# Moving the window and local-row DMAs of the first phase from the SP queue to the ACT queue, and a chunk-major one-hot layout with twinned tags in the second phase

A Trainium2 kernel in raw Bass, reviewed for correctness before it was run.

## The reference

~~~python
import numpy as np
import jax
import jax.numpy as jnp
def _softmax(x, axis=-1):
    return jax.nn.softmax(x, axis=axis)
def _gelu(x):
    return jax.nn.gelu(x, approximate=True)
def _silu(x):
    return jax.nn.silu(x)
def _sigmoid(x):
    return jax.nn.sigmoid(x)
def _layernorm(x, axis=-1, eps=1e-05):
    m = jnp.mean(x, axis=axis, keepdims=True)
    v = jnp.var(x, axis=axis, keepdims=True)
    return (x - m) / jnp.sqrt(v + eps)
def _scatter_add(tgt, idx, src, axis=0):
    return tgt.at[idx].add(src)
def _segment_sum(src, seg, n):
    return jax.ops.segment_sum(src, seg, n)
kernel_name = 'mk_gnn_resnorm_d1_gnn_r8_f53b0b'
def setup_inputs(seed: int=0):
    np.random.seed(seed)
    _w = jnp.asarray
    def _rec_inputs():
        import jax
        import jax.numpy as jnp
        _gk = jax.random.key(seed)
        x = -0.0001006 + 1 * jax.random.normal(jax.random.fold_in(_gk, 1), (6250, 96), jnp.float32)
        src = jax.random.randint(jax.random.fold_in(_gk, 2), (200000,), 0, 6250, jnp.int32)
        dst = jnp.minimum((6250 * jax.random.uniform(jax.random.fold_in(_gk, 3), (200000,)) ** 2.0).astype(jnp.int32), 49999)
        _o = jnp.argsort(dst, stable=True)
        src = src[_o]
        dst = dst[_o]
        return (x, src, dst)
    x, src, dst = _rec_inputs()
    def _L0_gnn_setup():
        import jax, jax.numpy as jnp
        import numpy as np
        N_NODES = 6250
        N_EDGES = 100000
        D_MODEL = 96
        HEADS = 4
        key = jax.random.key(seed)
        ks = jax.random.split(key, 6)
        scale = 1.0 / np.sqrt(D_MODEL)
        return {'embeds': jax.random.normal(ks[0], (N_NODES, D_MODEL), dtype=jnp.float32), 'qW': jax.random.normal(ks[1], (D_MODEL, D_MODEL), dtype=jnp.float32) * scale, 'kW': jax.random.normal(ks[2], (D_MODEL, D_MODEL), dtype=jnp.float32) * scale, 'vW': jax.random.normal(ks[3], (D_MODEL, D_MODEL), dtype=jnp.float32) * scale, 'rows': jax.random.randint(ks[4], (N_EDGES,), 0, N_NODES, dtype=jnp.int32), 'cols': jax.random.randint(ks[5], (N_EDGES,), 0, N_NODES, dtype=jnp.int32)}
    _L0_gnn_all = _L0_gnn_setup()
    _L0_gnn_in = {k: v for k, v in _L0_gnn_all.items() if k in ('qW', 'kW', 'vW')}
    del _L0_gnn_all
    return {'x': x, 'src': src, 'dst': dst, 'L0_gnn_qW': _L0_gnn_in['qW'], 'L0_gnn_kW': _L0_gnn_in['kW'], 'L0_gnn_vW': _L0_gnn_in['vW']}
def reference(x, src, dst, L0_gnn_qW, L0_gnn_kW, L0_gnn_vW):
    import jax
    import jax.numpy as jnp
    def _L0_gnn_ref(embeds, qW, kW, vW, rows, cols):
        import jax, jax.numpy as jnp
        import numpy as np
        N_NODES = 6250
        N_EDGES = 100000
        D_MODEL = 96
        HEADS = 4
        nvar, d = embeds.shape
        dh = d // HEADS
        e = rows.shape[0]
        q = (embeds[rows] @ qW).reshape(e, HEADS, dh)
        k = (embeds[cols] @ kW).reshape(e, HEADS, dh)
        v = (embeds[cols] @ vW).reshape(e, HEADS, dh)
        scores = jnp.clip(jnp.einsum('ehd,ehd->eh', q, k), -10.0, 10.0)
        exp_s = jnp.exp(scores)
        norms = jax.ops.segment_sum(exp_s, rows, num_segments=nvar)[rows]
        w = exp_s / (norms + 1e-08)
        res = jax.ops.segment_sum(w[:, :, None] * v, rows, num_segments=nvar).reshape(nvar, d)
        return embeds + res
    x = _layernorm(x + _L0_gnn_ref(x, L0_gnn_qW, L0_gnn_kW, L0_gnn_vW, src, dst), axis=-1)
    return x
_drawn_inputs = setup_inputs
def setup_inputs(seed=0):
    import zlib
    import numpy as np
    out = dict(_drawn_inputs(seed))
    spreads = {}
    factors = {}
    for name, (base, spread) in spreads.items():
        noise = np.random.default_rng([zlib.crc32(name.encode()), seed]).standard_normal(out[name].shape)
        drawn = base * np.exp(spread * noise) if base else spread * noise
        out[name] = jnp.asarray(drawn.astype(out[name].dtype))
    for name, factor in factors.items():
        out[name] = (out[name] * factor).astype(out[name].dtype)
    return out
~~~

## The kernel before

This version passed the check below.

Parts that the change does not touch are left out, as marked.

~~~python
from contextlib import ExitStack
import concourse.bass as bass
from concourse import mybir
ALU = mybir.AluOpType
ACT = mybir.ActivationFunctionType
AX = mybir.AxisListType
F32 = mybir.dt.float32
BF16 = mybir.dt.bfloat16
F16 = mybir.dt.float16
I32 = mybir.dt.int32
U32 = mybir.dt.uint32
P = 128
HEADS = 4
CLIP = 10.0
EPS_W = 1e-8
EPS_LN = 1e-5
COLS = 14
QUAD = 2
RUN = 4
RB = 4
NCH = RB * RUN
HC = 2
KPART = 4
TSLOT = 4
WROW = 196
TAG = 192
BLK = 4
PAIR = 2
CH = BLK * PAIR
SBI = 8
HOTS = 4
HOTF = 8
MSGS = 4
LQ = 3
LA = 7
GSEM = 2
PSEM = 4
HI, LO = 7, 8
HG = 16
PB = 1
UP = 64
RUN_BITS, P_BITS = 2, 7
FAR = 1 << 20
def gnn_program(nc, x, src, dst, wq, wk, wv, out):
    N, D = x.shape
    E = src.shape[0]
    DH = D // HEADS
    NT = -(-N // P)
    NB = NT + 1
    FULL_NT = N // P
    NREST = N - FULL_NT * P
    NTAB = (NT + 1) * P
    EIT = COLS * P
    ITERS = -(-E // EIT)
    EDGE_ROWS = 96
    EREST = E - (ITERS - 1) * EIT
    NG = ITERS
    NQ = NG // QUAD
    HB = COLS // HC
    GH = QUAD * HB
    KPARTS = NCH // KPART
    RUNS = RB * P
    MOST_RUNS = (E + (RUN - 1) * NT * NG) // RUN
    NPAIR = -(-(MOST_RUNS // P + NT) // PAIR)
    NBLK = NPAIR * PAIR
    FULL = MOST_RUNS // P
    NBATCH = NG // HG
    PIECES = NBATCH // PB
    HROWS = HI * HG
    TT = UP + NB
    JS = -(-NPAIR // SBI)
    PER_J = SBI * PAIR
    HALF_J = PER_J // 2
    ALIGN = 4
    FRONT = LA * PAIR
    assert all((FRONT + HALF_J - lag * PAIR) % ALIGN == 0 for lag in (LQ, LA)) and HALF_J % ALIGN == 0
    SORTED = NBLK * P
    AW = D + HEADS
    NV = 2
    TW = NV * NCH
    SPREAD_BITS, TAG_BITS = 10, 8
    ROUND = 1.5 * 2.0 ** 23
    TI = FULL_NT // TSLOT
    assert TI % 2 == 0
    HALF = TSLOT // 2
    XRING = 3
    CLEAR_STEPS = 10
    CLEARS = 4
# ... lines 89 to 93 left out
    CUTS = (0, 15, 29, 41, NT)
    CHUNKS = list(zip(CUTS, CUTS[1:]))
    DIVIDED = (2, 3)
    kv3 = nc.dram_tensor("kv3_table", (NTAB, 3 * 2 * D), BF16).ap()
    rows_dram = nc.dram_tensor("sorted_rows", (SORTED, RUN * WROW), F32).ap()
    local_dram = nc.dram_tensor("sorted_local", (2, QUAD * NCH, P), F16).ap()
    with ExitStack() as ctx:
        def sb(name, shape, dt):
            return ctx.enter_context(nc.sbuf_tensor(name, shape, dt))
        def sem(name):
            return ctx.enter_context(nc.semaphore(name))
# ... lines 105 to 109 left out
        ident_b = sb("ident_b", [P, P], BF16)
        ident_h = sb("ident_h", [P, P], F16)
        below_h = sb("below_h", [P, P], F16)
        below2_h = sb("below2_h", [P, 2, UP], F16)
        ones_h = sb("ones_h", [P, 8], F16)
        one_row = sb("one_row", [P, NG], F32)
        node_col = sb("node_col", [P, 1], F32)
        far_col = sb("far_col", [P, 1], F32)
        node_row = sb("node_row", [P, P, HC], F16)
        node1_row = sb("node1_row", [P, P, CH], BF16)
        tile_row = sb("tile_row", [P, NB, HC], F16)
        ch_row = sb("ch_row", [P, NCH, HC], F16)
        run_row = sb("run_row", [P, RUNS], F16)
        blk_row = sb("blk_row", [P, NBLK], F16)
        pad_rows = sb("pad_rows", [P, RUN * WROW], F32)
        q3 = sb("q3", [P, NB, 3, D], BF16)
        acc = sb("acc", [P, NB, AW], F32)
        cols_work = sb("cols_work", [P, 6, NG * COLS // 2], F32)
        def columns(n):
# ... lines 129 to 139 left out
        WORK = 28360
# ... lines 141 to 160 left out
        MOVE_END = at
# ... lines 162 to 181 left out
        ONEHOTS_END = at
# ... lines 183 to 240 left out
        jump_c, at = share(at, [1], F32)
        total_i, at = share(at, [2], I32)
        base_c, at = share(at, [1], F32)
        end_c, at = share(at, [1], F32)
        ended, at = share(at, [FULL], F16)
        tile_f, at = share(at, [FULL], F32)
        live_f, at = share(at, [FULL], F32)
        assert at <= 3 * EIT
        blk, at = share(0, [SBI, PAIR, BLK, WROW], F32)
        tags, at = share(at, [SBI, CH], BF16)
        hot, at = share(at, [HOTS, P, CH], BF16)
        hot_f, at = share(at, [HOTF, CH, P], F32)
        hot_T, at = share(at, [2, CH, P], BF16)
        qk, at = share(at, [CH, D], F32)
        score, at = share(at, [SBI, CH * HEADS], F32)
        clipped, at = share(at, [SBI, CH, HEADS], F32)
        msg, at = share(at, [MSGS, CH, AW], F32)
        sq_all, at = share(0, [NT, D], F32)
        inv, at = share(at, [NT, HEADS], F32)
        stat, at = share(at, [5, NT], F32)
        def ps(name, words):
            return ctx.enter_context(nc.psum_tensor(name, [P, words], F32))
# ... lines 263 to 369 left out
        NCONST = 44
        RANK_STEPS = 9
# ... lines 372 to 393 left out
        def second_phase(eng, emit):
# ... lines 395 to 399 left out
            emit(JS, drain=True)
        def counts(eng, n, per, low):
            return {i: times(eng, n, per, i) for i in range(low, per + 1)
                    if not (isinstance(n, int) and n * per + i <= 0)}
        def group_done(eng, by, u, at, back=0):
            if (i := u // GSEM + 1 - back * G2) in at:
                eng.wait_ge(by[u % GSEM], at[i])
# ... lines 407 to 420 left out
        def moved_out(eng, u, c, p):
            if not (isinstance(c, int) and c < 2):
                eng.wait_ge(scattered[p][u], times(eng, c, 8 * RB, -8 * RB * p))
        def all_moved(eng):
            for u in range(QUAD):
                for p in range(2):
                    eng.wait_ge(scattered[p][u], 8 * RB * NQ)
        def words(eng, regs, table, at, most):
            eng.reg_load(regs, table[0:1, bass.ds(at, len(regs))])
            return [eng.snap(r, min_val=0, max_val=most) for r in regs]
        def tiles_of(eng, regs, j, lag, half):
            at = times(eng, j, PER_J, FRONT - lag * PAIR + half * HALF_J)
            eng.reg_load(regs[half * HALF_J:(half + 1) * HALF_J], tile_i[0:1, bass.ds(at, HALF_J)])
# ... lines 434 to 436 left out
        TARGETS_AT = {2: (0, 1), 3: (2, 3)}
        BASES_AT = 3
        PIECES_AT = {4: (0, 1), 5: (2, 3), 6: (4, 5), 7: (6,)}
# ... lines 440 to 445 left out
        STAT_INV = 1
        STAT_MEAN, STAT_VAR = (2, 3, 5, 7), (4, 6, 8, 9)
        n = [hi - lo for lo, hi in CHUNKS]
        SQUARES = (n[0], n[0] + n[1], n[0] + n[1] + 1 + n[2], NT + 2)
        ROOTS = (n[0] + n[1] + 1, n[0] + n[1] + n[2] + 2, NT + 3, NT + 4)
# ... lines 451 to 456 left out
        def _(pool):
            pool.memset(ident_f[:], 0.0).then_inc(consts, 1)
            pool.memset(ident_b[:], 0.0).then_inc(consts, 1)
            pool.memset(ident_h[:], 0.0).then_inc(consts, 1)
            pool.memset(below_h[:], 1.0).then_inc(consts, 1)
# ... lines 462 to 482 left out
                                   pattern=[[0, 1]], channel_multiplier=1).then_inc(consts, 1)
            pool.affine_select(out=step3[:], in_=step3[:], compare_op=ALU.is_ge, fill=1.0, base=P - 3,
                               pattern=[[0, NG], [P, 3]], channel_multiplier=-1).then_inc(consts, 1)
            for held, pattern, start, by in (
                    (in_row, [[0, RB], [1, P]], 0, 0), (of_row, [[P, RB], [0, P]], 0, 0),
                    (place_i[:, 0:1], [[0, 1]], 0, 1), (spread_h, [[-1, LO], [0, 2], [1, UP]], 0, 0),
                    (group_h, [[0, LO], [1, HG]], 0, 0), (low_row, [[1, LO], [0, HG * COLS]], 0, 0),
                    (high_row, [[LO, HI], [0, HG * COLS]], 0, 0),
                    (node_col[:], [[0, 1]], 0, 1), (node_row[:], [[1, P], [0, HC]], 0, 0),
                    (node1_row[:], [[1, P], [0, CH]], 1, 0), (tile_row[:], [[1, NB], [0, HC]], 0, 0),
                    (ch_row[:], [[1, NCH], [0, HC]], 0, 0), (run_row[:], [[1, RUNS]], 0, 0),
                    (blk_row[:], [[1, NBLK]], 0, 0)):
                pool.iota(held, pattern, base=start, channel_multiplier=by,
                          allow_small_or_imprecise_dtypes=True).then_inc(consts, 1)
            pool.memset(ones_f[:], 1.0).then_inc(consts, 1)
            pool.memset(ones_h[:], 1.0).then_inc(consts, 1)
            pool.memset(one_row[:], 1.0).then_inc(consts, 1)
            pool.memset(last3, 0.0).then_inc(consts, 1)
            pool.memset(zeros_b, 0.0).then_inc(consts, 1)
            pool.memset(q3[:, FULL_NT:NB], 0.0).then_inc(consts, 1)
            pool.memset(slot0[:], 0.0).then_inc(consts, 1)
            pool.memset(stair, 0.0).then_inc(consts, 1)
# ... lines 505 to 509 left out
            pool.memset(tile_i[:, FRONT + FULL + NT:], NT).then_inc(later_consts, 1)
            pool.iota(start_i[:, FULL:FULL + NT], [[1, NT]], base=FULL, channel_multiplier=0).then_inc(later_consts, 1)
            pool.memset(start_i[:, FULL + NT:], 0).then_inc(later_consts, 1)
            for t in range(TI):
# ... lines 514 to 516 left out
                if t < CLEAR_STEPS:
                    pool.memset(acc[:, NB * t // CLEAR_STEPS:NB * (t + 1) // CLEAR_STEPS], 0.0).then_inc(later_consts, 1)
            pool.wait_ge(mid_made, TI + 1)
            pool.tensor_tensor(last3[0:NREST, :, 2], rest[0:NREST, TI % 2, 0], last3[0:NREST, :, 1], ALU.subtract
                               ).then_inc(low_made, 1)
            pool.wait_ge(tables_made, 2)
            over = pool.value_load(flag_i[0:1, 0:1], min_val=0, max_val=1)
            for n in range(2):
                pool.wait_ge(table_out[n], 16 * (TI // 2))
            pool.wait_ge(rest_out, 32)
            pool.wait_ge(tails_out, 16 * NT)
            pool.memset(payload[:, :, :, :, TAG + 1:WROW].rearrange("p o u c w -> p (o u c) w"), 0.0).then_inc(pads_made, 1)
            pool.wait_ge(pads_made, 2)
            last_place = pool.to_reg(SORTED - 1)
            last_row = pool.to_reg(NTAB - 1)
            def filled(u, at_c):
                for part in range(KPARTS):
                    group_done(pool, pay_made[part], u, at_c)
                group_done(pool, tag_kept, u, at_c)
            def scatter(u, at_c, p):
                group_done(pool, place_made, u, at_c)
                pool.sem_inc(pool_turn, 1)
# ... lines 539 to 548 left out
            SLOW = 15
            FAR_COLS = NCH // 2
            def slow(c, p):
                at_c, at = counts(pool, c, G2, 1), pool.snap(c & 7)
                for u in range(QUAD):
# ... lines 554 to 582 left out
                    pool.wait_ge(slow_step, made[9])
                    pool.tensor_tensor(payload[:, p, u, :, TAG], far_part, tag_part, ALU.add).then_inc(slow_step, 1)
                    pool.wait_ge(slow_step, made[10])
                    pool.sem_inc(pool_turn, 1)
# ... lines 587 to 627 left out
        def _(sp):
# ... lines 629 to 651 left out
            for t in range(TI):
# ... lines 653 to 661 left out
                sp.dma_start(kv3[t * TSLOT * P:(t + 1) * TSLOT * P, :].rearrange("(s p) w -> p s w", p=P),
                             parts3[:, t % 2, :, 0:2].rearrange("p s x a d -> p s (x a d)")).then_inc(table_out[t % 2], 16)
            clear(TI)
            sp.wait_ge(low_made, TI + 1)
            sp.dma_start(kv3[FULL_NT * P:NT * P, :], last3[:, 0:2].rearrange("p x a d -> p (x a d)")
                         ).then_inc(rest_out, 16)
            sp.wait_ge(consts, NCONST)
            sp.dma_start(kv3[NT * P:NTAB, :], zeros_b).then_inc(rest_out, 16)
            regs = [sp.alloc_register(f"word{k}") for k in range(PER_J)]
            sp.wait_ge(tables_made, 1)
            for n in range(2):
                sp.wait_ge(table_out[n], 16 * (TI // 2))
            sp.wait_ge(rest_out, 32)
            def bases(c):
                return words(sp, regs[0:QUAD], base_i, times(sp, c, QUAD), N - 1)
            def window_of(u, lo, at_c):
                group_done(sp, kv_made[KPARTS - 1], u, at_c)
                sp.dma_start(window[:, u].rearrange("p x a b -> p (x a b)"), kv3[bass.ds(lo, P), :]
                             ).then_inc(window_in[u], 16)
            def emit(a, b, c, p=None):
                following = c is None or not isinstance(c, int) or c + 1 < NQ
                if c is None and b == 1:
                    los = bases(0)
                    for u in range(QUAD):
                        window_of(u, los[u], {})
                if c is not None and following:
                    c1 = plus(sp, c, 1)
                    los, at_c = bases(c1), counts(sp, c, G2, 1)
                if b is not None:
                    half = bass.ds(low_bits(sp, b, 1), 1)
                    sp.wait_ge(local_rows_made, plus(sp, b, 1))
                    sp.sem_inc(sp_turn, 1)
                    sp.dma_start(local_dram[half].rearrange("o r p -> (o r) p"), local_rows[0:QUAD * NCH, :]
                                 ).then_inc(local_out, 16)
                if c is not None and following:
                    window_of(0, los[0], at_c)
                if b is not None:
                    sp.wait_ge(local_out, times(sp, b, 16, 16))
                    sp.sem_inc(sp_turn, 1)
                    if not zero(b):
                        sp.wait_ge(brow_in, times(sp, b, 16))
                        sp.sem_inc(sp_turn, 1)
                    if not (isinstance(b, int) and b < 2):
                        sp.wait_ge(pick_made[(QUAD - 1) % GSEM], times(sp, b, G2, -G2))
                        sp.sem_inc(sp_turn, 1)
                    sp.dma_start(brow[:, half].rearrange("p o u w -> p (o u w)"),
                                 local_dram[half].rearrange("o r p -> o (r p)").to_broadcast([P, QUAD * NCH * P])
                                 ).then_inc(brow_in, 16)
                if c is not None and following:
                    for u in range(1, QUAD):
                        window_of(u, los[u], at_c)
            first_phase(sp, emit)
            sp.wait_ge(tables_made, 2)
            all_moved(sp)
            def blocks(j):
                if isinstance(j, int) and j == JS:
                    return
                starts = words(sp, regs[0:PER_J], start_i, times(sp, j, PER_J), NBLK - 1)
                at_j = counts(sp, j, P2, 1 - P2)
                for k in range(min(SBI, NPAIR - j * SBI) if isinstance(j, int) else SBI):
# ... lines 722 to 733 left out
            for c, (lo, hi) in enumerate(CHUNKS):
                sp.wait_ge(y_made, hi)
                full = min(hi, FULL_NT)
                sp.dma_start(out[lo * P:full * P, :].rearrange("(t p) d -> p t d", p=P),
                             acc[:, lo:full, 0:D]).then_inc(stored, 16)
                if hi == NT:
                    sp.dma_start(out[FULL_NT * P:N, :], acc[0:NREST, FULL_NT, 0:D]).then_inc(stored, 16)
            sp.wait_ge(stored, 16 * (len(CHUNKS) + 1))
        @block.scalar
        def _(act):
            def turned_x(t):
# ... lines 745 to 747 left out
                if t >= 2:
                    act.wait_ge(proj_made, 2 * (t - 1))
                act.activation(xT[0:D, t % 2, 0:n, 0:rows], xT_ps[t % 2][:, 0:n, 0:rows], ACT.Copy).then_inc(xT_kept, 1)
            def high(t):
                if t >= 2:
                    act.wait_ge(table_out[t % 2], 16 * (t // 2))
                    act.wait_ge(q_kept, t - 1)
                for h in range(2):
# ... lines 756 to 758 left out
            def mid(t):
                act.wait_ge(rest_made, 2 * t + 2)
                act.activation(parts3[:, t % 2, :, :, 1], rest[:, t % 2], ACT.Copy).then_inc(mid_made, 1)
            def keep_q(t):
                act.wait_ge(low_made, t + 1)
                act.activation(q3[:, t * TSLOT:(t + 1) * TSLOT], parts3[:, t % 2, :, 2], ACT.Copy).then_inc(q_kept, 1)
            turned_x(0)
            turned_x(1)
            for t in range(TI + 1):
# ... lines 768 to 773 left out
                for n in TARGETS_AT.get(t, ()):
                    act.wait_ge(turned_dst, n + 1)
                    act.activation(columns_of(dcol_i, n), turned_edges(n), ACT.Copy).then_inc(kept_dst, 1)
                if t + 2 <= TI:
                    turned_x(t + 2)
            act.wait_ge(proj_made, 2 * TI + 1)
            act.activation(last3[0:NREST, :, 0], proj_ps[0][0:NREST, 0], ACT.Copy).then_inc(high_made, 1)
            keep_q(TI - 1)
            act.wait_ge(rest_made, 2 * TI + 1)
            act.activation(last3[0:NREST, :, 1], rest[0:NREST, TI % 2, 0], ACT.Copy).then_inc(mid_made, 1)
            act.wait_ge(low_made, TI + 1)
            act.wait_ge(consts, NCONST)
            act.activation(q3[0:NREST, FULL_NT], last3[0:NREST, 2], ACT.Copy).then_inc(q_kept, 1)
            def emit(a, b, c, p=None):
                if c is not None:
                    p = parity(c, p)
                    done_c = counts(act, c, G2, 1)
                    at_c = bass.ds(low_bits(act, c, 7), 1)
                def rows(u):
                    moved_out(act, u, c, p)
                    act.activation(payload[:, p, u, :, TAG], sorted_v[:, at_c, u, 0:NCH].rearrange("p o w -> p (o w)"),
                                   ACT.Copy).then_inc(tag_kept[u % GSEM], 1)
                    for part in range(KPARTS):
                        group_done(act, kv_made[part], u, done_c)
                        act.activation(payload[:, p, u, KPART * part:KPART * (part + 1), 0:2 * D].rearrange("p (b k) w -> p b k w", b=2),
                                       kv_ps[part % 2], ACT.Copy).then_inc(pay_made[part][u % GSEM], 1)
                if b is not None:
                    b1 = plus(act, b, 1)
                    act.wait_ge(sort_made, b1)
                    if not zero(b):
                        act.wait_ge(local_turned, b)
                    act.activation(local_v[:, 0:QUAD * NCH].rearrange("p (u j) -> p u j", u=QUAD), sort_ps[:, :, NCH:TW], ACT.Copy)
                    act.activation(sorted_v[:, bass.ds(low_bits(act, b, 7), 1)].rearrange("p o u w -> p (o u) w"),
                                   sort_ps[:, :, 0:TW], ACT.Copy).then_inc(values_kept, 1)
                if b is not None:
                    if not zero(b):
                        act.wait_ge(local_out, times(act, b, 16))
                    act.wait_ge(local_turned, b1)
                    act.activation(local_rows[0:QUAD * NCH, :], turned_v[0:QUAD * NCH], ACT.Copy).then_inc(local_rows_made, 1)
                if c is not None:
                    rows(0)
                    rows(1)
            first_phase(act, emit)
            all_moved(act)
            def attend(j, drain=False):
                at_j = counts(act, j, P2, -P2)
                loaded = counts(act, j, 16 * PAIR, 16 * PAIR)
                for s in range(SBI):
                    if at := lagged(s, 0, j, drain):
                        k, back = at
                        act.wait_ge(blk_in[k], loaded[16 * PAIR])
                        act.activation(tags[:, k, :].rearrange("p (m c) -> p m c", m=PAIR), blk[:, k, :, :, TAG],
                                       ACT.Copy).then_inc(tag_made[k % PSEM], 1)
                    if at := lagged(s, 4, j, drain):
                        k, back = at
                        pair_done(act, clip_made, k, back, at_j)
                        ring_free(act, sum_made, k, back, at_j, MSGS)
                        act.activation(msg[:, k % MSGS, :, D:AW], clipped[:, k], ACT.Exp
                                       ).then_inc(exp_made[k % PSEM], 1)
                    if at := lagged(s, 2, j, drain):
                        k, back = at
                        pair_done(act, turned_made, k, back, at_j)
                        ring_free(act, q_made, k, back, at_j, 2)
                        act.activation(hot_T[:, k % 2], turned[k % 2], ACT.Copy).then_inc(hotT_made[k % PSEM], 1)
                        pair_done(act, hot_made, k, back, at_j)
                        ring_free(act, sum_made, k, back, at_j, HOTF)
                        act.activation(hot_f[:, k % HOTF], hot[:, k % HOTS].rearrange("p n c -> p c n"), ACT.Copy
                                       ).then_inc(hotf_made[k % PSEM], 1)
            second_phase(act, attend)
            def squares(c):
                lo, hi = CHUNKS[c]
                act.wait_ge(stat_made, STAT_MEAN[c])
                for t in range(lo, hi):
                    act.activation(sq_all[:, t, :], acc[:, t, 0:D], ACT.Square, bias=stat[:, 1, t:t + 1],
                                   accum_out=stat[:, 2, t:t + 1]).then_inc(square_made, 1)
            def root(c):
                lo, hi = CHUNKS[c]
                act.wait_ge(stat_made, STAT_VAR[c])
                act.activation(stat[:, 4, lo:hi], stat[:, 3, lo:hi], ACT.Sqrt).then_inc(square_made, 1)
            squares(0)
            squares(1)
# ... lines 855 to 861 left out
        def _(pe):
            IDENT_F = 11
            pe.wait_ge(consts, IDENT_F)
            def turn_x(t):
# ... lines 866 to 869 left out
                for s in range(TSLOT if t < TI else 1):
                    mm = pe.transpose(xT_ps[t % 2][:, s, 0:n], x_in[0:n, t % XRING, s, :], ident_f[0:n, 0:n])
                mm.then_inc(xT_made, 1)
            def project(t):
                pe.wait_ge(xT_kept, t + 1)
                for h in range(2):
                    if t:
                        pe.wait_ge(rest_made, 2 * t - 1 + h)
                    for s in range(HALF):
                        mm = pe.matmul(proj_ps[h][:, s].rearrange("p x d -> p (x d)"), xT[0:D, t % 2, h * HALF + s, :], weights[0:D, :],
                                       start=True, stop=True)
                    mm.then_inc(proj_made, 1)
            def turn_edges(n, held, done):
                for k in range(turn_cols(n)):
                    at = 4 * n + k
                    mm = pe.transpose(turn_in[n % 2][:, k * ITERS:(k + 1) * ITERS],
                                      held[0:ITERS, at * P:(at + 1) * P], ident_f[0:ITERS, 0:ITERS])
                mm.then_inc(done, 1)
            def sources():
                pe.wait_ge(edges_f, 1)
# ... lines 890 to 893 left out
            def targets(ns):
                pe.wait_ge(edges_f, 2)
                for n in ns:
# ... lines 897 to 899 left out
                    turn_edges(n, dest_f, turned_dst)
            def bases():
                pe.wait_ge(diag_made, 1)
                pe.wait_ge(kept_dst, 4)
# ... lines 904 to 907 left out
            def piece(i):
# ... lines 909 to 911 left out
                for b in range(PB):
                    for c in range(COLS):
                        mm = pe.matmul(found_ps[i % 2][:, b, :].rearrange("p (l g) -> p l g", l=LO),
                                       high_hot[:, i % 2, b].rearrange("p h (g c) -> p h g c", c=COLS)[:, :, :, c],
                                       low_hot[:, i % 2, b].rearrange("p l (g c) -> p l g c", c=COLS)[:, :, :, c],
                                       start=(c == 0), stop=(c == COLS - 1))
                mm.then_inc(piece_made, 1)
            def totals():
                pe.wait_ge(found_made, PIECES)
                for lo in range(LO):
                    mm = pe.matmul(hist_ps.rearrange("p (b g) -> p b g", b=NBATCH),
                                   select_h[0:HROWS, lo].rearrange("p a t -> p (a t)")[:, 0:TT], found[0:HROWS, :, lo, :],
                                   start=(lo == 0), stop=(lo == LO - 1))
                mm.then_inc(hist_made, 1)
            def starts():
                below2 = below2_h[0:NB].rearrange("p a t -> p (a t)")[:, 0:TT]
                pe.wait_ge(runs_made, 1)
                pe.matmul(run0_ps, below2, runs_h[0:NB, :], start=True, stop=True)
                pe.matmul(base_t_ps, below2, full_h[0:NB, 0:1], start=True, stop=True).then_inc(starts_made, 1)
            def steps():
                pe.wait_ge(delta_made, 1)
                pe.matmul(step_ps, ident_f[0:NB, 0:NB], delta[0:NB, :], start=True, stop=False)
                pe.matmul(step_ps, before_f[0:NB, 0:NB], ended_at[0:NB, :], start=False, stop=True).then_inc(step_made, 1)
            def tiles_of_blocks():
                pe.wait_ge(delta_made, 2)
                pe.matmul(tile_ps, ones_h[0:NB, 0:1], ended[0:NB, 0:FULL], start=True, stop=True).then_inc(step_made, 1)
            turn_x(0)
            pe.wait_ge(loads, 48)
# ... lines 940 to 962 left out
            pe.matmul(proj_ps[0][0:NREST, 0].rearrange("p x d -> p (x d)"), xT[0:D, TI % 2, 0, 0:NREST], weights[0:D, :], start=True, stop=True
                      ).then_inc(proj_made, 1)
            pe.wait_ge(tables_made, 1)
            def emit(a, b, c, p=None):
                if a is not None:
# ... lines 968 to 972 left out
                def kv(u):
# ... lines 974 to 978 left out
                    for n in range(RB):
                        mm = pe.matmul(dest_ps[:, u, n, :], stair[:, u % 2, n * P:(n + 1) * P],
                                       step3[:, bass.ds(times(pe, c, QUAD, u), 1), :].rearrange("p o d -> p (o d)"),
                                       start=True, stop=True)
                    mm.then_inc(dest_made[u % GSEM], 1)
                    group_done(pe, pick_made, u, done_c)
                    pe.wait_ge(window_in[u], c16)
                    for k in range(NCH):
                        part = k // KPART
# ... lines 988 to 998 left out
                        if k % KPART == KPART - 1:
                            mm.then_inc(kv_made[part][u % GSEM], 1)
                def turn_places():
                    pe.wait_ge(values_kept, b1)
                    pe.transpose(turned_v, local_v, ident_h[:]).then_inc(local_turned, 1)
                def sort(u):
                    pe.wait_ge(oneh_made[u], b1)
                    if u == 0:
                        pe.wait_ge(vals_made, times(pe, b, NV, NV))
                        if not zero(b):
                            pe.wait_ge(local_rows_made, b)
                    for n in range(COLS):
                        at = HB * u + n // HC
                        mm = pe.matmul(sort_ps[:, u, :].rearrange("p (v j) -> p v j", v=NV), oneh[:, at, :, n % HC],
                                       vals[:, at, :, :, n % HC], start=(n == 0), stop=(n == COLS - 1))
                    if u == QUAD - 1:
                        mm.then_inc(sort_made, 1)
                def first_slots():
                    pe.wait_ge(hits_made, a1)
                    if not zero(a):
                        pe.wait_ge(masked_made, times(pe, a, QUAD))
                    for n in range(COLS):
                        pe.matmul(slots, below_h[:], hits[:, 0, :, n // HC, :, n % HC], start=(n == 0), stop=False)
                    for u in range(QUAD):
                        mm = pe.matmul(slots[:, u, :], slot0[:, bass.ds(times(pe, a, QUAD, u), 1)].to_broadcast([P, P]),
                                       ident_h[:, 0:NB], start=False, stop=(u == QUAD - 1))
                    mm.then_inc(slots_made, 1)
                if b is not None:
                    for u in range(QUAD):
# ... lines 1028 to 1035 left out
            first_phase(pe, emit)
            pe.wait_ge(tables_made, 2)
            all_moved(pe)
            tiles = [pe.alloc_register(f"tile{k}") for k in range(PER_J)]
            def attend(j, drain=False):
                at_j = counts(pe, j, P2, -P2)
                for s in range(SBI):
                    if at := lagged(s, 6, j, drain):
# ... lines 1044 to 1047 left out
                        for m in range(PAIR):
                            for c in range(BLK):
                                mm = pe.matmul(sums[k % 2][:, m, :], hot_f[:, k % HOTF, m * BLK + c, :],
                                               msg[:, k % MSGS, m * BLK + c, :], start=(c == 0), stop=(c == BLK - 1))
                        mm.then_inc(sum_made[k % PSEM], 1)
                    if s == 0 or s == SBI // 2 and not drain:
                        tiles_of(pe, tiles, j, LQ, s // (SBI // 2))
                    if at := lagged(s, 2, j, drain):
                        k, back = at
                        pair_done(pe, hot_made, k, back, at_j)
                        ring_free(pe, hotT_made, k, back, at_j, 2)
                        for c in range(CH):
                            mm = pe.transpose(turned[k % 2][:, c, :], hot[:, k % HOTS, :, c], ident_b[:])
                        mm.then_inc(turned_made[k % PSEM], 1)
                    if at := lagged(s, LQ, j, drain):
                        k, back = at
                        pair_done(pe, hotT_made, k, back, at_j)
                        ring_free(pe, qk_made, k, back, at_j, 2)
                        for m in range(PAIR):
                            tile = pe.snap(tiles[PAIR * s + m], min_val=0, max_val=NT)
                            for c in range(BLK):
                                for i in range(3):
                                    mm = pe.matmul(q_ps[k % 2][:, m, c, :], hot_T[:, k % 2, m * BLK + c, :],
                                                   q3[:, bass.ds(tile, 1), i, :].rearrange("p a d -> p (a d)"),
                                                   start=(i == 0), stop=(i == 2))
                        mm.then_inc(q_made[k % PSEM], 1)
            second_phase(pe, attend)
        @block.vector
        def _(dve):
# ... lines 1077 to 1238 left out
            def emit(a, b, c, p=None):
# ... lines 1240 to 1269 left out
                def values():
# ... lines 1271 to 1277 left out
                    for v, held in enumerate((src_tag, dst_near)):
                        dve.tensor_tensor(vals[:, :, v], onej, quad_of(held, a).unsqueeze(2)
                                          .to_broadcast([P, GH, NCH, HC]), ALU.mult).then_inc(vals_made, 1)
                def parts(i):
                    at = slice(i * GH // 2, (i + 1) * GH // 2)
# ... lines 1283 to 1291 left out
                def slot_sums():
                    dve.wait_ge(masked_made, times(dve, a, QUAD, QUAD))
                    dve.tensor_reduce(slot_f.rearrange("p (g c) -> p g c", g=GH), masked.rearrange("p g t c -> p g c t"),
                                      AX.X, ALU.add).then_inc(rank_step, 1)
# ... lines 1296 to 1338 left out
            def attend(j, drain=False):
# ... lines 1340 to 1352 left out
                for s in range(SBI):
# ... lines 1354 to 1356 left out
                        pair_done(dve, score_made, k, back, at_j)
                        dve.tensor_scalar(clipped[:, k].rearrange("p c h -> p (c h)"), score[:, k], -CLIP, CLIP,
                                          ALU.max, ALU.min).then_inc(clip_made[k % PSEM], 1)
                    add(s, 1)
                    if at := lagged(s, 1, j, drain):
                        k, back = at
                        pair_done(dve, tag_made, k, back, at_j)
                        ring_free(dve, hotf_made, k, back, at_j, HOTS)
                        ring_free(dve, turned_made, k, back, at_j, HOTS)
                        dve.tensor_tensor(hot[:, k % HOTS], tags[:, k, :].unsqueeze(1).to_broadcast([P, P, CH]),
                                          node1_row[:], ALU.is_equal).then_inc(hot_made[k % PSEM], 1)
                    if at := lagged(s, 3, j, drain):
                        k, back = at
                        pair_done(dve, q_made, k, back, at_j)
                        ring_free(dve, score_made, k, back, at_j, 1)
                        dve.tensor_tensor(qk.rearrange("p (m c) d -> p m c d", m=PAIR), q_ps[k % 2],
                                          blk[:, k, :, :, 0:D], ALU.mult).then_inc(qk_made[k % PSEM], 1)
                    if s == 1:
                        tiles_of(dve, tiles, j, LA, 1)
                    elif s == SBI // 2 + 1 and not drain:
# ... lines 1377 to 1388 left out
            def means(c):
# ... lines 1390 to 1396 left out
                link(dve.tensor_reduce(stat[:, 0, lo:hi], y, AX.X, ALU.add))
                dve.tensor_scalar(stat[:, 1, lo:hi], stat[:, 0, lo:hi], -1.0 / D, None, ALU.mult).then_inc(stat_made, 1)
            def variances(c):
                lo, hi = CHUNKS[c]
                dve.wait_ge(square_made, SQUARES[c])
                link(dve.tensor_scalar(stat[:, 3, lo:hi], stat[:, 2, lo:hi], 1.0 / D, EPS_LN, ALU.mult, ALU.add))
                dve.reciprocal(stat[:, 3, lo:hi], stat[:, 3, lo:hi]).then_inc(stat_made, 1)
            def normed(c):
                lo, hi = CHUNKS[c]
# ... lines 1406 to 1422 left out
_INS = ["x", "src", "dst", "L0_gnn_qW", "L0_gnn_kW", "L0_gnn_vW"]
def kernel(**inputs):
# ... lines 1425 to 1429 left out
    for name in _INS:
        a = np.ascontiguousarray(inputs[name])
        arrays[f"in_{name}"] = a
        args.append(nc.dram_tensor(f"in_{name}", a.shape, mybir.dt.from_np(a.dtype), kind="ExternalInput").ap())
    x, src, dst, wq, wk, wv = args
    out = nc.dram_tensor("out", arrays["in_x"].shape, F32, kind="ExternalOutput").ap()
# ... lines 1436 to 1439 left out
~~~

## The change

The first phase now issues the window loads and the store of the sorted local rows from ACT. ACT already produces or drains the data involved, so its own waits and program order replace a round trip through SP, and SP keeps only the broadcast load into `brow`. In the second phase `hot` becomes `[HOTS, CH, P]`, and each tag is stored twice, so that every operand of the comparison has an innermost unit-step pair of bf16 elements. This suits the Vector engine's packed 16-bit mode and gives the transposes and the `hot_f` copy contiguous reads.

~~~diff
--- before.py
+++ after.py
@@ -26,8 +26,9 @@
 TAG = 192
 BLK = 4
 PAIR = 2
 CH = BLK * PAIR
+TWIN = 2
 SBI = 8
 HOTS = 4
 HOTF = 8
 MSGS = 4
@@ -115,9 +116,9 @@
         one_row = sb("one_row", [P, NG], F32)
         node_col = sb("node_col", [P, 1], F32)
         far_col = sb("far_col", [P, 1], F32)
         node_row = sb("node_row", [P, P, HC], F16)
-        node1_row = sb("node1_row", [P, P, CH], BF16)
+        node1_row = sb("node1_row", [P, P], BF16)
         tile_row = sb("tile_row", [P, NB, HC], F16)
         ch_row = sb("ch_row", [P, NCH, HC], F16)
         run_row = sb("run_row", [P, RUNS], F16)
         blk_row = sb("blk_row", [P, NBLK], F16)
@@ -246,10 +247,10 @@
         tile_f, at = share(at, [FULL], F32)
         live_f, at = share(at, [FULL], F32)
         assert at <= 3 * EIT
         blk, at = share(0, [SBI, PAIR, BLK, WROW], F32)
-        tags, at = share(at, [SBI, CH], BF16)
-        hot, at = share(at, [HOTS, P, CH], BF16)
+        tags, at = share(at, [SBI, CH, TWIN], BF16)
+        hot, at = share(at, [HOTS, CH, P], BF16)
         hot_f, at = share(at, [HOTF, CH, P], F32)
         hot_T, at = share(at, [2, CH, P], BF16)
         qk, at = share(at, [CH, D], F32)
         score, at = share(at, [SBI, CH * HEADS], F32)
@@ -488,9 +489,9 @@
                     (place_i[:, 0:1], [[0, 1]], 0, 1), (spread_h, [[-1, LO], [0, 2], [1, UP]], 0, 0),
                     (group_h, [[0, LO], [1, HG]], 0, 0), (low_row, [[1, LO], [0, HG * COLS]], 0, 0),
                     (high_row, [[LO, HI], [0, HG * COLS]], 0, 0),
                     (node_col[:], [[0, 1]], 0, 1), (node_row[:], [[1, P], [0, HC]], 0, 0),
-                    (node1_row[:], [[1, P], [0, CH]], 1, 0), (tile_row[:], [[1, NB], [0, HC]], 0, 0),
+                    (node1_row[:], [[1, P]], 1, 0), (tile_row[:], [[1, NB], [0, HC]], 0, 0),
                     (ch_row[:], [[1, NCH], [0, HC]], 0, 0), (run_row[:], [[1, RUNS]], 0, 0),
                     (blk_row[:], [[1, NBLK]], 0, 0)):
                 pool.iota(held, pattern, base=start, channel_multiplier=by,
                           allow_small_or_imprecise_dtypes=True).then_inc(consts, 1)
@@ -667,36 +668,11 @@
                          ).then_inc(rest_out, 16)
             sp.wait_ge(consts, NCONST)
             sp.dma_start(kv3[NT * P:NTAB, :], zeros_b).then_inc(rest_out, 16)
             regs = [sp.alloc_register(f"word{k}") for k in range(PER_J)]
-            sp.wait_ge(tables_made, 1)
-            for n in range(2):
-                sp.wait_ge(table_out[n], 16 * (TI // 2))
-            sp.wait_ge(rest_out, 32)
-            def bases(c):
-                return words(sp, regs[0:QUAD], base_i, times(sp, c, QUAD), N - 1)
-            def window_of(u, lo, at_c):
-                group_done(sp, kv_made[KPARTS - 1], u, at_c)
-                sp.dma_start(window[:, u].rearrange("p x a b -> p (x a b)"), kv3[bass.ds(lo, P), :]
-                             ).then_inc(window_in[u], 16)
             def emit(a, b, c, p=None):
-                following = c is None or not isinstance(c, int) or c + 1 < NQ
-                if c is None and b == 1:
-                    los = bases(0)
-                    for u in range(QUAD):
-                        window_of(u, los[u], {})
-                if c is not None and following:
-                    c1 = plus(sp, c, 1)
-                    los, at_c = bases(c1), counts(sp, c, G2, 1)
                 if b is not None:
                     half = bass.ds(low_bits(sp, b, 1), 1)
-                    sp.wait_ge(local_rows_made, plus(sp, b, 1))
-                    sp.sem_inc(sp_turn, 1)
-                    sp.dma_start(local_dram[half].rearrange("o r p -> (o r) p"), local_rows[0:QUAD * NCH, :]
-                                 ).then_inc(local_out, 16)
-                if c is not None and following:
-                    window_of(0, los[0], at_c)
-                if b is not None:
                     sp.wait_ge(local_out, times(sp, b, 16, 16))
                     sp.sem_inc(sp_turn, 1)
                     if not zero(b):
                         sp.wait_ge(brow_in, times(sp, b, 16))
@@ -706,11 +682,8 @@
                         sp.sem_inc(sp_turn, 1)
                     sp.dma_start(brow[:, half].rearrange("p o u w -> p (o u w)"),
                                  local_dram[half].rearrange("o r p -> o (r p)").to_broadcast([P, QUAD * NCH * P])
                                  ).then_inc(brow_in, 16)
-                if c is not None and following:
-                    for u in range(1, QUAD):
-                        window_of(u, los[u], at_c)
             first_phase(sp, emit)
             sp.wait_ge(tables_made, 2)
             all_moved(sp)
             def blocks(j):
@@ -783,9 +756,24 @@
             act.activation(last3[0:NREST, :, 1], rest[0:NREST, TI % 2, 0], ACT.Copy).then_inc(mid_made, 1)
             act.wait_ge(low_made, TI + 1)
             act.wait_ge(consts, NCONST)
             act.activation(q3[0:NREST, FULL_NT], last3[0:NREST, 2], ACT.Copy).then_inc(q_kept, 1)
+            base_regs = [act.alloc_register(f"base{u}") for u in range(QUAD)]
+            act.wait_ge(tables_made, 1)
+            for n in range(2):
+                act.wait_ge(table_out[n], 16 * (TI // 2))
+            act.wait_ge(rest_out, 32)
+            def window_of(u, lo):
+                act.dma_start(window[:, u].rearrange("p x a b -> p (x a b)"), kv3[bass.ds(lo, P), :]
+                              ).then_inc(window_in[u], 16)
             def emit(a, b, c, p=None):
+                following = c is not None and not (isinstance(c, int) and c + 1 >= NQ)
+                if c is None and b == 1:
+                    los = words(act, base_regs, base_i, 0, N - 1)
+                    for u in range(QUAD):
+                        window_of(u, los[u])
+                if following:
+                    los = words(act, base_regs, base_i, times(act, plus(act, c, 1), QUAD), N - 1)
                 if c is not None:
                     p = parity(c, p)
                     done_c = counts(act, c, G2, 1)
                     at_c = bass.ds(low_bits(act, c, 7), 1)
@@ -809,11 +797,16 @@
                     if not zero(b):
                         act.wait_ge(local_out, times(act, b, 16))
                     act.wait_ge(local_turned, b1)
                     act.activation(local_rows[0:QUAD * NCH, :], turned_v[0:QUAD * NCH], ACT.Copy).then_inc(local_rows_made, 1)
+                    act.wait_ge(local_rows_made, b1)
+                    act.dma_start(local_dram[bass.ds(low_bits(act, b, 1), 1)].rearrange("o r p -> (o r) p"),
+                                  local_rows[0:QUAD * NCH, :]).then_inc(local_out, 16)
                 if c is not None:
-                    rows(0)
-                    rows(1)
+                    for u in range(QUAD):
+                        rows(u)
+                        if following:
+                            window_of(u, los[u])
             first_phase(act, emit)
             all_moved(act)
             def attend(j, drain=False):
                 at_j = counts(act, j, P2, -P2)
@@ -821,10 +814,11 @@
                 for s in range(SBI):
                     if at := lagged(s, 0, j, drain):
                         k, back = at
                         act.wait_ge(blk_in[k], loaded[16 * PAIR])
-                        act.activation(tags[:, k, :].rearrange("p (m c) -> p m c", m=PAIR), blk[:, k, :, :, TAG],
-                                       ACT.Copy).then_inc(tag_made[k % PSEM], 1)
+                        act.activation(tags[:, k].rearrange("p (m c) i -> p m c i", m=PAIR),
+                                       blk[:, k, :, :, TAG].unsqueeze(3).to_broadcast([P, PAIR, BLK, TWIN]), ACT.Copy
+                                       ).then_inc(tag_made[k % PSEM], 1)
                     if at := lagged(s, 4, j, drain):
                         k, back = at
                         pair_done(act, clip_made, k, back, at_j)
                         ring_free(act, sum_made, k, back, at_j, MSGS)
@@ -836,9 +830,9 @@
                         ring_free(act, q_made, k, back, at_j, 2)
                         act.activation(hot_T[:, k % 2], turned[k % 2], ACT.Copy).then_inc(hotT_made[k % PSEM], 1)
                         pair_done(act, hot_made, k, back, at_j)
                         ring_free(act, sum_made, k, back, at_j, HOTF)
-                        act.activation(hot_f[:, k % HOTF], hot[:, k % HOTS].rearrange("p n c -> p c n"), ACT.Copy
+                        act.activation(hot_f[:, k % HOTF], hot[:, k % HOTS], ACT.Copy
                                        ).then_inc(hotf_made[k % PSEM], 1)
             second_phase(act, attend)
             def squares(c):
                 lo, hi = CHUNKS[c]
@@ -1056,9 +1050,9 @@
                         k, back = at
                         pair_done(pe, hot_made, k, back, at_j)
                         ring_free(pe, hotT_made, k, back, at_j, 2)
                         for c in range(CH):
-                            mm = pe.transpose(turned[k % 2][:, c, :], hot[:, k % HOTS, :, c], ident_b[:])
+                            mm = pe.transpose(turned[k % 2][:, c, :], hot[:, k % HOTS, c, :], ident_b[:])
                         mm.then_inc(turned_made[k % PSEM], 1)
                     if at := lagged(s, LQ, j, drain):
                         k, back = at
                         pair_done(pe, hotT_made, k, back, at_j)
@@ -1362,10 +1356,12 @@
                         k, back = at
                         pair_done(dve, tag_made, k, back, at_j)
                         ring_free(dve, hotf_made, k, back, at_j, HOTS)
                         ring_free(dve, turned_made, k, back, at_j, HOTS)
-                        dve.tensor_tensor(hot[:, k % HOTS], tags[:, k, :].unsqueeze(1).to_broadcast([P, P, CH]),
-                                          node1_row[:], ALU.is_equal).then_inc(hot_made[k % PSEM], 1)
+                        dve.tensor_tensor(hot[:, k % HOTS].rearrange("p c (n i) -> p c n i", i=TWIN),
+                                          tags[:, k].unsqueeze(2).to_broadcast([P, CH, P // TWIN, TWIN]),
+                                          node1_row[:].rearrange("p (n i) -> p n i", i=TWIN).unsqueeze(1)
+                                          .to_broadcast([P, CH, P // TWIN, TWIN]), ALU.is_equal).then_inc(hot_made[k % PSEM], 1)
                     if at := lagged(s, 3, j, drain):
                         k, back = at
                         pair_done(dve, q_made, k, back, at_j)
                         ring_free(dve, score_made, k, back, at_j, 1)
~~~

## The check

The check is the build for the chip, then a run in the instruction-level simulator with its race detector on. The run must end, and the outputs must be finite and agree with the reference within bounds. The ways it can end:

A. it passes
B. a data race: two accesses to the same memory (SBUF, PSUM or DRAM) that nothing orders, a PSUM bank conflict among them
C. a semaphore race: a wait that different increments can meet, or an increment or clear that is not ordered with a wait and can change what the wait sees
D. deadlock or hang: instructions wait on each other for ever, whether the build finds the cycle, the simulator stops, or the run times out
E. NaN or inf turns up in an output or on the way
F. wrong values: finite, but they differ from the reference by more than the check allows
G. a read of memory that was never written or still holds another tile's data, or an access out of bounds
H. the build refuses the kernel: no space, an operand or instruction that the hardware rules do not allow, or a check of the builder such as low-precision accumulation
I. the chip stops the program with an error

## The review, before the run

**One-hot layout.** The output `[P, 8, 64, 2]` is compared with tags stepped `[2,8],[0,64],[1,2]` and `node1_row` stepped `[0,8],[2,64],[1,2]`. That is three free dimensions, as in the existing `values()`. The result is `hot[c, n] = tags[c] == n+1`. Both readers are updated: `hot[:, k % HOTS, c, :]` in the transpose and the straight copy to `hot_f`. The values 1..128 are exact in bf16. Ring waits are unchanged.

**Space.** Second-phase words are blk 12544, tags 64, hot 2048, hot_f 8192, hot_T 1024, qk 768, score 256, clipped 256 and msg 3200. The total is 28352. That fits `WORK = 28360` if the limit is counted in words. `node1_row` shrinks, and the count of `consts` increments does not change.

**Window loads.**
- `rows(u)` waits for every `kv_made[part]` of trip c before `window_of(u, los[u])`, so PE has finished reading the old window.
- PE waited for `window_in[u]` before those matmuls, so increments of two loads never mix.
- `lo` is at most 6249, and 6249+128 lies inside the 6400 rows of `kv3`.
- ACT repeats the waits on `tables_made`, `table_out` and `rest_out`.
- The windows for c=0 are issued at b=1, and the last c issues none. Both match the old code.

**local_rows.** ACT waits `local_rows_made >= b1` before the store and `local_out >= 16*b` before the next overwrite. Safe.

**local_out and brow_in counts.** Store b+1 is issued only after `local_out >= 16*(b+1)`. SP waits `brow_in >= 16*b` before load b. No wait can be met by mixed increments.

**brow.** The wait on `pick_made` still guards the half being overwritten. Safe.

**Deadlock.** ACT's local store precedes `rows`, as the copy already did. Windows for c+1 depend on `kv_made` and `moved_out` of trip c. No cycle appears.

**local_dram reuse.** This is the least trusted place. The buffer has two halves. Store b writes half b&1, and SP's broadcast load b-2 reads that same half.

In the old code both DMAs were issued by SP. In trip b-1 SP passed `sp.wait_ge(brow_in, times(sp, b, 16))`, which there means `brow_in >= 16*(b-1)`, so loads 0..b-2 had landed. Only then did trip b issue its store. The write-after-read was closed by SP's program order.

Now ACT issues the store, and ACT never waits on `brow_in`. Its `local_out >= 16*b` covers only its own stores. SP's waits do not hold ACT back.

An indirect chain has to be sought. The condition `c is None and b == 1` puts c at b-2.
- Before store b, ACT has finished `rows` of c=b-3. Through `kv_made` and `pick_made` this proves only load b-3.
- `rows` of c=b-2 comes after the store in the same trip.
- `sort_made` and `local_turned` rest on `oneh` and `vals`. Those appear to be built in the a stage one trip earlier, where the vector engine has only picked c=b-3.
- `hits_made` for a=b+1 could carry the fact if the hidden vector order picks before making hits. In the drain trip with b=NQ-1, a should be None, and that path vanishes.

With NQ=56, store 55 rewrites half 1 while nothing visible orders it after load 53. Store 2 against load 0 is the first such pair.

In real time the load has probably finished. The race detector asks for an ordering edge, however. The Trainium skill's page "DMA: Bandwidth & Descriptors" says only the completion semaphore orders one DMA against another. A wait on ACT for `brow_in >= 16*(b-1)` before the store would close it. The remaining doubt is the hidden vector-engine order.

Chances: A 25, B 61, C 4, D 3, E 1, F 2, G 1, H 3, I 0.

Forecast: B

## The result

The version failed with a data race.

~~~text
RaceCondition: Single-core race (core 0)
WRITE(sorted_local) without proper synchronization with prior op READ(sorted_local) that updates brow_in to 16, but this WRITE only waited on brow_in >= 0. Both are SDMA packets (numbered per (queue, engine) ring, over the whole run, in the order their producers registered them): prior is packets on HWDGE queue of SP (qSPDynamicHW) engines 0,1,2,3,4,5,6,7,8,9,10,11,12,13,14,15 (#85 on engine 0); current is packets on HWDGE queue of Activation (qActDynamicHW) engines 0,1,2,3,4,5,6,7,8,9,10,11,12,13,14,15 (#4 on engine 0): different DMA queues, and nothing but a waited semaphore orders packets a [cut]
Prior Instruction I-890 :  SP DMACopy out=[dt.float16@work_set+29696:[[56720, 128], [1, 4096]]] in=[dt.float16@sorted_local_set:[[0, 128], [1, 4096]]] queue=qSPDynamicHW mode=Copy oob_is_err=True cce_op=AluOpType.bypass single_packet=False ant_dge_precooked=True  update:S[brow_in]+=16
Current Instruction I-1643 : ACT DMACopy wait:S[local_rows_made]>=3 out=[dt.float16@sorted_local_set:[[128, 32], [1, 128]]] in=[dt.float16@work_set+53056:[[56720, 32], [1, 128]]] queue=qActDynamicHW mode=Copy oob_is_err=True cce_op=AluOpType.bypass single_packet=False ant_dge_precooked=True  update:S[local_out]+=16
~~~

## The repair

A later version passed the same check. Against the failing version:

~~~diff
--- before.py
+++ after.py
@@ -792,18 +792,20 @@
                         act.wait_ge(local_turned, b)
                     act.activation(local_v[:, 0:QUAD * NCH].rearrange("p (u j) -> p u j", u=QUAD), sort_ps[:, :, NCH:TW], ACT.Copy)
                     act.activation(sorted_v[:, bass.ds(low_bits(act, b, 7), 1)].rearrange("p o u w -> p (o u) w"),
                                    sort_ps[:, :, 0:TW], ACT.Copy).then_inc(values_kept, 1)
                 if b is not None:
                     if not zero(b):
                         act.wait_ge(local_out, times(act, b, 16))
                     act.wait_ge(local_turned, b1)
                     act.activation(local_rows[0:QUAD * NCH, :], turned_v[0:QUAD * NCH], ACT.Copy).then_inc(local_rows_made, 1)
+                    if not (isinstance(b, int) and b < 2):
+                        act.wait_ge(brow_in, times(act, b, 16, -16))
                     act.wait_ge(local_rows_made, b1)
                     act.dma_start(local_dram[bass.ds(low_bits(act, b, 1), 1)].rearrange("o r p -> (o r) p"),
                                   local_rows[0:QUAD * NCH, :]).then_inc(local_out, 16)
                 if c is not None:
                     for u in range(QUAD):
                         rows(u)
                         if following:
                             window_of(u, los[u])
             first_phase(act, emit)
~~~

## Why

**The fault.** `local_dram` has two halves, chosen by the low bit of `b`. Store b writes half b&1. The broadcast load b-2 into `brow` reads the same half, so store b must not start until load b-2 has landed.

Before the change SP issued both DMAs. In trip b-1, SP passed `sp.wait_ge(brow_in, times(sp, b, 16))`, which in that trip meant `brow_in >= 16*(b-1)`. Only then did it reach trip b and issue the store. No line said that this wait also protected `local_dram`; SP's program order made it do so.

The change moves the store to ACT: `act.dma_start(local_dram[bass.ds(low_bits(act, b, 1), 1)]...)`. The wait on `brow_in` stays with SP. Two of ACT's waits before the store bear on its buffers:
- `act.wait_ge(local_out, times(act, b, 16))` covers ACT's own earlier stores.
- `act.wait_ge(local_rows_made, b1)` covers the copy into `local_rows`.

Neither concerns the load that reads the half.

**The message, counted out.** The current instruction waits `S[local_rows_made]>=3`. That wait is on `b1`, which is b+1, so it is store 2, into half 0. The prior instruction raises `brow_in` to 16, so it is the first load, b=0, reading half 0.

Before store 2, ACT has run no `rows` at all. The branch `c is None and b == 1` shows that c is still None at b=1, so `rows` first runs in trip 2 at the earliest. Inside a trip `rows` comes after the store. The waits on `kv_made` that might have carried news of the pick, and so of the load, have therefore not been passed. The checker found no other path: `this WRITE only waited on brow_in >= 0`.

**The repair.** One guarded wait is added before the store: `act.wait_ge(brow_in, times(act, b, 16, -16))`. For b=2 it asks for 16, which is load 0 complete. In general 16*(b-1) means loads 0 to b-2 complete. The count cannot be filled early by a later load, because SP issues load b only after `brow_in >= 16*b`. The loads run one at a time.

The guard `isinstance(b, int) and b < 2` skips the first two stores, which write halves that no load has read. Load b-2 waits for store b-2, for the loads before it and for older picks, and none of these waits for store b, so the wait closes no cycle.

This is a cure and not a silencer. ACT now waits for the completion of the reading DMA before it overwrites that DMA's source. The repair is the only difference from the failing version, and the result passed. The window loads on ACT, the twinned tags and the new `hot` layout therefore had no part in the failure.

**Not settled.** The message names one pair and is cut at its end. It does not show whether every later store was unordered too, because part of the vector engine's order in the first phase is left out.

## On a chip

It could do harm: if SP's load 0 ran late, ACT's store 2 would overwrite its source, and `brow` would receive another trip's local rows, which could give wrong values with no error. The Trainium skill's page "DMA: Bandwidth & Descriptors" says that the ordering a kernel author has between two DMAs is a wait on the first one's completion semaphore. No run on a chip is shown, and between store 0, which load 0 waits for, and store 2 ACT still has store 1 and its waits on the sorts of trips 1 and 2, so a bad overlap may be rare.

## The review in hindsight

The review was right. The deciding step was to ask what had protected `local_dram` in the old code. It found the answer in SP's wait on `brow_in` of the trip before: "The write-after-read was closed by SP's program order." It then noted that "ACT never waits on `brow_in`", named store 2 against load 0 as the first pair, and gave the wait `brow_in >= 16*(b-1)`, which is the repair's count.

One thing could be added. The worked example went to the drain, store 55 after load 53, because there the possible path through `hits_made` vanishes. The first pair is easier to judge for ACT's own waits. With c None through b=1, no `rows` call precedes store 2, so ACT has passed no `kv_made` wait at all by then. For that pair the vector engine's left-out order stayed in doubt before the run, as the review said.

## What to carry to other kernels

When a DMA moves to another issuing engine, list every wait the old engine had passed before it, including waits from earlier trips that were written for a different buffer. Each one that protected the moved DMA has to be passed by the new engine too, directly or through a chain of semaphores, unless something else, such as an explicit drain for the new engine's own compute, gives the same order. For a double-buffered DRAM staging area, check both directions: the load after the store, and the store of trip b after the load of trip b-2. A wait on the store's own completion count shows that earlier stores have landed; it says nothing of a load on another queue that those stores did not wait for.
